# A change to a kernel

A Trainium2 kernel in raw Bass. Each change is traced through the code before it is run; then its result is given, and at the end why.

## The inputs

From the reference program:

~~~python
kernel_name = 'mk_vit_tower_d2_tok_img1024_r4_d17c4e'
~~~

The reference program's inputs, by name, type and shape:

~~~text
x: float32 [16, 3, 96, 96]
L0_tok_W: float32 [256, 768]
L0_tok_b: float32 [256]
L0_tok_cls_token: float32 [1, 1, 256]
L0_tok_pos_embed: float32 [1, 37, 256]
L0_attn_W_kv: float32 [256, 64]
L0_attn_g_kv: float32 [64]
L0_attn_W_kdec: float32 [64, 256]
L0_attn_W_vdec: float32 [64, 256]
L0_attn_W_q: float32 [256, 128]
L0_attn_W_qdec: float32 [128, 256]
L0_attn_W_krope: float32 [256, 512]
L0_attn_W_qrope: float32 [128, 512]
L0_attn_W_o: float32 [256, 256]
L0_ffn_shared_up: float32 [1, 256, 1024]
L0_ffn_shared_down: float32 [1, 1024, 256]
L0_ffn_routed_up: float32 [8, 256, 1024]
L0_ffn_routed_down: float32 [8, 1024, 256]
L0_ffn_router_w: float32 [256, 8]
L1_attn_w_in: float32 [256, 256]
L1_attn_w_x: float32 [256, 96]
L1_attn_w_dt: float32 [64, 256]
L1_attn_b_dt: float32 [256]
L1_attn_A_log: float32 [256, 16]
L1_attn_Dp: float32 [256]
L1_ffn_gate_weight: float32 [64, 256]
L1_ffn_e_bias: float32 [64]
L1_ffn_w1: float32 [64, 128, 256]
L1_ffn_w2: float32 [64, 256, 128]
L1_ffn_w3: float32 [64, 128, 256]
L1_ffn_shared_gate: float32 [256, 256]
L1_ffn_shared_up: float32 [256, 256]
L1_ffn_shared_down: float32 [256, 256]
~~~

## The kernel

This version passes the check below. Parts that the changes do not touch are left out, as marked.

~~~python
from contextlib import ExitStack
import numpy as np
import concourse.bass as bass
from concourse import mybir
F32 = mybir.dt.float32
BF16 = mybir.dt.bfloat16
ALU = mybir.AluOpType
ACT = mybir.ActivationFunctionType
AX = mybir.AxisListType
P = 128
B = 16
T = 37
NT = B * T
NTILE = -(-NT // P)
ROWS = [min(P, NT - P * t) for t in range(NTILE)]
NPAD = NTILE * P
HALF = NT // 2
D = 256
# ... lines 19 to 31 left out
SCR_CB = (10 + 1 + 1 + 1 + 1 + 1 + 4 + 4 + 6 + 2) * NT
# ... lines 33 to 46 left out
NS = 16
# ... lines 48 to 50 left out
NR1, NGRP, TOPG, TOPK = 64, 8, 4, 8
CAP = 256
SCALE1 = 2.5
SLOTS1 = 2
ND1, NS1 = 40, 72
NLIST = ND1 + NS1
MC = 128
PAIRS_MAX = ND1 // 2
GROUP = 4
# ... lines 60 to 62 left out
LA_AT = 1 + 2 * NLIST
LT_AT = LA_AT + 1
# ... lines 65 to 67 left out
REMOVED = -3e38
def vit_tower(nc, A, out):
    ctx = ExitStack()
    with ctx:
# ... lines 72 to 75 left out
        PS = ctx.enter_context(nc.psum_tensor("PS", [P, 8, 512], F32))
# ... lines 77 to 79 left out
        stats = sb("stats", [P, NTILE, 6])
# ... lines 81 to 83 left out
        ident = sb("ident", [P, P])
# ... lines 85 to 88 left out
        before = sb("before", [P, 8, 8])
# ... lines 90 to 112 left out
        scratch = sb("scratch", [P, SCR])
# ... lines 114 to 182 left out
        r5 = sb("r5", [P, NTILE])
        cmp_gt = sb("cmp_gt", [P, NTILE, 8, 8])
        cmp_eq = sb("cmp_eq", [P, NTILE, 8, 8])
        rank = sb("rank", [P, NTILE, 8])
        BA = 4
        RING = 6
        (u, dt, dtu, spa, spb, bT, cT, inpT, rest, barA, hs, hc, du) = views(
            (P, (2, NT)), (P, (2, NT)), (P, (2, NT)), (P, (2, NT)), (P, (2, NT)),
            (NS, (NT,)), (NS, (NT,)), (NS, (NT,)), (96, (NT,)),
            (P, (BA, NT)), (P, (2, 2, NT)), (P, (RING, NT)), (P, (2, NT)))
        cb_sb = scratch[:, SCR_CB:SCR_CB + 2 * NT].rearrange("p (b n) -> p b n", b=2)
# ... lines 194 to 196 left out
        zerosb = sb("zerosb", [P, 512], BF16)
# ... lines 198 to 212 left out
        scores = sb("scores", [P, NTILE, NR1])
        sfc = sb("sfc", [P, NTILE, NR1])
        top8g = sb("top8g", [P, NTILE * NGRP, 8])
        gscore = sb("gscore", [P, NTILE, NGRP])
        tmp = sb("tmp", [P, NTILE, NR1])
        top8 = sb("top8", [P, NTILE, 8])
        chosen = sb("chosen", [P, NTILE, NR1])
        chosenb = sb("chosenb", [P, NTILE, NR1], BF16)
        gates1 = sb("gates1", [P, NTILE, NR1 + 2])
        validb = sb("validb", [P, NTILE], BF16)
# ... lines 223 to 232 left out
        lists = sb("lists", [1, LT_AT + 1], mybir.dt.int32)
# ... lines 234 to 282 left out
        barA_ready, ib_mm, cb_mm, scanned = sem("barA_ready"), sem("ib_mm"), sem("cb_mm"), sem("scanned")
        cb_ready, hcp_ready, pair_ready, pair_used = (sem(n) for n in ("cb_ready", "hcp_ready", "pair_ready", "pair_used"))
        hcg_ready = sem("hcg_ready")
        hc_ready, hc_used, yscan_mm = sem("hc_ready"), sem("hc_used"), sem("yscan_mm")
        sig_ready, choice_ready = sem("sig_ready"), sem("choice_ready")
# ... lines 288 to 295 left out
        wsp_in = [sem(f"wsp_in{q}") for q in range(GROUP)]
# ... lines 297 to 302 left out
        BY_POOL = (3, 7, 11)
        def low_product(eng, n):
            if n in BY_POOL:
                eng.wait_ge(hcg_ready, sum(k <= n for k in BY_POOL))
            else:
                eng.wait_ge(hc_ready, sum(k not in BY_POOL for k in range(n + 1)))
# ... lines 309 to 316 left out
        def _(sp):
# ... lines 318 to 322 left out
            sp.dma_start(ident[:, :], A["ident"]).then_inc(pos_in, 16)
# ... lines 324 to 360 left out
            with sp.Fori(0, iters0 - 1) as i:
                for s in range(SLOTS0):
                    e = sp.value_load(items[0:1, bass.ds(i * SLOTS0 + (SLOTS0 + s), 1)], min_val=1, max_val=E0 - 1)
# ... lines 364 to 376 left out
            for t in range(NTILE):
                sp.wait_ge(xn_ready, 3 * NTILE + t + 1)
                sp.dma_start(xg[t * P:t * P + ROWS[t], 0:D], xn[0:ROWS[t], t, :]).then_inc(xg_in, 16)
            def load_up(d, x, s):
                e = sp.value_load(lists[0:1, d], min_val=0, max_val=NR1 - 1)
# ... lines 382 to 387 left out
            def load_sparse(i, q):
                e = sp.value_load(lists[0:1, bass.ds(i * GROUP + (SE + q), 1)], min_val=0, max_val=NR1 - 1)
                sp.wait_ge(sy_mm, i * GROUP + (q + 1))
                sp.dma_start(wsp[:, q, :], A["w1"][e]).then_inc(wsp_in[q], 16)
            sp.wait_ge(route1_step, 3)
            first = [load_up(slice(DE + s, DE + s + 1), 2 + s, s) for s in range(SLOTS1)]
# ... lines 394 to 396 left out
            mixed = sp.value_load(lists[0:1, LA_AT:LA_AT + 1], min_val=1, max_val=NR1 // GROUP)
            total = sp.value_load(lists[0:1, LT_AT:LT_AT + 1], min_val=2, max_val=PAIRS_MAX - 1)
            sp.wait_ge(choice_ready, 2)
            sp.dma_start(xg[0:4 * P, D:XGW].rearrange("(t p) e -> p t e", p=P), gates1[:, 0:4, :]).then_inc(xg_in, 16)
            sp.dma_start(xg[4 * P:NT, D:XGW], gates1[0:ROWS[4], 4, :]).then_inc(xg_in, 16)
            with sp.Fori(0, mixed) as i:
# ... lines 403 to 408 left out
            with sp.Fori(mixed, total) as i:
# ... lines 410 to 413 left out
            for t in range(NTILE):
                if t == 0:
                    sp.wait_ge(acc_added, 3)
                sp.wait_ge(y1_taken, total * (3 * SLOTS1) + (12 + t // 2 + 1))
                sp.dma_start(out[t * P:t * P + ROWS[t], :], h[0:ROWS[t], t, :]).then_inc(out_done, 16)
# ... lines 419 to 424 left out
        def _(pool):
# ... lines 426 to 433 left out
            for u in range(2 * NG):
# ... lines 435 to 437 left out
                nc.gpsimd.tensor_tensor(prob[0:rows, u % PROBS, :, 0:rows], prob[0:rows, u % PROBS, :, 0:rows],
                                        rsum[0:rows, g % 2, 8 * x:8 * x + 8].unsqueeze(2).broadcast_to([rows, 8, rows]),
                                        ALU.mult).then_inc(p_ready, 1)
# ... lines 441 to 443 left out
            for t in range(NTILE):
                for k in range(K0):
                    nc.gpsimd.indirect_dma_start(
                        rows_by_expert, bass.IndirectOffsetOnAxis(ap=slots[0:ROWS[t], k, t:t + 1], axis=0),
                        xn[0:ROWS[t], t, :], None).then_inc(sorted_out, 16)
            pool.wait_ge(items_ready, 1)
            iters0 = pool.value_load(items[0:1, ITERS_AT:ITERS_AT + 1], min_val=2, max_val=PAIRS0 + 1)
# ... lines 451 to 455 left out
            before_last = [pool.value_load(items[0:1, BEFORE_LAST + s:BEFORE_LAST + s + 1], min_val=0,
                                           max_val=PAIRS0) for s in range(SLOTS0)]
# ... lines 458 to 464 left out
            def fetch(k):
                for t in range(NTILE):
                    nc.gpsimd.indirect_dma_start(
                        yg[0:ROWS[t], k, t, :], None, rows_by_expert,
                        bass.IndirectOffsetOnAxis(ap=slots[0:ROWS[t], k, t:t + 1], axis=0)).then_inc(yg_in[k][t], 16)
# ... lines 470 to 484 left out
            nc.gpsimd.tensor_tensor(rest[32:32 + NS, :], cT, c3[0:NS, :], ALU.subtract).then_inc(c_rest, 1)
            pool.wait_ge(c_part, 2)
            nc.gpsimd.tensor_tensor(rest[64:64 + NS, :], rest[32:32 + NS, :], c3[32:32 + NS, :], ALU.subtract).then_inc(c_rest, 1)
            pool.wait_ge(inp_part, 1)
            pool.wait_ge(c_rest, 2)
            nc.gpsimd.tensor_tensor(rest[32:32 + NS, :], inpT, inp3[0:NS, :], ALU.subtract).then_inc(inp_rest, 1)
            pool.wait_ge(c_part, 3)
            pool.wait_ge(inp_part, 2)
            nc.gpsimd.tensor_tensor(rest[64:64 + NS, :], rest[32:32 + NS, :], inp3[32:32 + NS, :], ALU.subtract).then_inc(inp_rest, 1)
            pool.wait_ge(inp_rest, 2)
            for n in range(NS):
                pool.wait_ge(cb_ready, n + 1)
                if n in BY_POOL:
                    pool.wait_ge(scanned, 2 * n + 1)
                    pool.wait_ge(hc_used, n - 2)
# ... lines 500 to 505 stand in the diff
                    else:
                        pool.wait_ge(pair_used, (n - 2) // 2)
                nc.gpsimd.tensor_tensor(hc[:, 3 + n % 3, :], hs[:, n % 2, 1, :], cb_sb[:, n % 2, :],
                                        ALU.mult).then_inc(hcp_ready, 1)
                if n % 2:
                    pool.wait_ge(hcp_ready, n + 1)
                    nc.gpsimd.tensor_tensor(hc[:, 3 + n % 3, :], hc[:, 3 + n % 3, :], hc[:, 3 + (n - 1) % 3, :],
                                            ALU.add).then_inc(pair_ready, 1)
            def passed():
                pool.sem_inc(pool_passed, 1)
                pool.wait_ge(pool_passed, 1)
# ... lines 517 to 522 left out
            mixed = pool.value_load(lists[0:1, LA_AT:LA_AT + 1], min_val=1, max_val=NR1 // GROUP)
# ... lines 524 to 526 left out
            with pool.Fori(0, mixed) as i:
# ... lines 528 to 539 left out
            for q in range(2):
                pool.wait_ge(acc_done[q], mixed * 32 + 16 * ZEROED)
                passed()
                pool.dma_start(acc_sb[:, q, 0:4, :], acc[q][0:4 * P, :].rearrange("(t p) d -> p t d", p=P)).then_inc(acc_in, 16)
                pool.dma_start(acc_sb[0:ROWS[4], q, 4, :], acc[q][4 * P:NT, :]).then_inc(acc_in, 16)
            for q in range(2):
                pool.wait_ge(xe1_in[q], mixed * 32 + 16)
        @block.scalar
        def _(act):
            steps = [0]
            def link(ins):
                steps[0] += 1
                ins.then_inc(act_step, 1)
                act.wait_ge(act_step, steps[0])
            def layernorm(l):
                act.wait_ge(var_ready, l + 1)
                nc.scalar.activation(std[:, :], mv[:, :, 1], ACT.Sqrt, bias=LN_EPS).then_inc(std_ready, 1)
                act.wait_ge(xT_mm, l + 1)
                nc.scalar.copy(xT[:, 1, :], PS[:, 2:4, :].rearrange("p b n -> p (b n)")[:, 0:NPAD]).then_inc(xT_hi, 1)
            layernorm(0)
# ... lines 560 to 634 left out
            layernorm(1)
# ... lines 636 to 643 left out
            iters0 = act.value_load(items[0:1, ITERS_AT:ITERS_AT + 1], min_val=2, max_val=PAIRS0 + 1)
# ... lines 645 to 679 left out
            nc.scalar.copy(bT.rearrange("p (b n) -> p b n", b=2), PS[0:NS, 4:6, 0:HALF]).then_inc(b_ready, 1)
            nc.scalar.copy(cT.rearrange("p (b n) -> p b n", b=2), PS[32:32 + NS, 4:6, 0:HALF]).then_inc(c_ready, 1)
            act.wait_ge(c_ready, 1)
            nc.scalar.copy(c3[0:NS, :], cT).then_inc(c_part, 1)
            act.wait_ge(a_ready, 1)
            act.wait_ge(ring_ready, 1)
            for n in range(NS):
                for c in range(2):
                    k = 2 * n + c
                    if k >= BA:
                        act.wait_ge(scanned, k - BA + 1)
# ... lines 691 to 695 left out
                if n == 0:
                    act.wait_ge(c_rest, 1)
                    nc.scalar.copy(c3[32:32 + NS, :], rest[32:32 + NS, :]).then_inc(c_part, 1)
                    act.wait_ge(inp_ready, 1)
                    nc.scalar.copy(inp3[0:NS, :], inpT).then_inc(inp_part, 1)
                    act.wait_ge(c_rest, 2)
                    nc.scalar.copy(c3[64:64 + NS, :], rest[64:64 + NS, :]).then_inc(c_part, 1)
                if n == 1:
                    act.wait_ge(inp_rest, 1)
                    nc.scalar.copy(inp3[32:32 + NS, :], rest[32:32 + NS, :]).then_inc(inp_part, 1)
                act.wait_ge(cb_mm, n + 1)
                if n >= 2:
                    low_product(act, n - 2)
                    act.wait_ge(hcp_ready, n - 1)
                nc.scalar.copy(cb_sb[:, n % 2, :], PS[:, 5:7, :].rearrange("p b n -> p (b n)")[:, 0:NT]).then_inc(cb_ready, 1)
                if n == 1:
                    act.wait_ge(inp_rest, 2)
                    nc.scalar.copy(inp3[64:64 + NS, :], rest[64:64 + NS, :]).then_inc(inp_part, 1)
# ... lines 714 to 728 left out
            mixed = act.value_load(lists[0:1, LA_AT:LA_AT + 1], min_val=1, max_val=NR1 // GROUP)
            total = act.value_load(lists[0:1, LT_AT:LT_AT + 1], min_val=2, max_val=PAIRS_MAX - 1)
            with act.Fori(0, mixed) as i:
                for s in range(2):
# ... lines 733 to 740 left out
                    for q in range(2):
                        act.wait_ge(sy_mm, hh * 2 + (GROUP + q + 1))
# ... lines 743 to 749 left out
        def _(dve):
            steps = [0]
            def step(ins):
                steps[0] += 1
                ins.then_inc(dve_step, 1)
            def settle():
                dve.wait_ge(dve_step, steps[0])
            def link(ins):
                step(ins)
                settle()
            def layernorm(l, with_stats=False):
                for t in range(0 if with_stats else NTILE):
                    step(nc.vector.bn_stats(stats[:, t, :], h[:, t, :]))
                settle()
                for t in range(NTILE):
                    last = nc.vector.bn_aggr(mv[:, t, :], stats[:, t, :])
                last.then_inc(var_ready, 1)
                dve.wait_ge(std_ready, l + 1)
                link(nc.vector.reciprocal(rstd[:, :], std[:, :]))
                for t in range(NTILE):
                    nc.vector.tensor_scalar(xn[:, t, :], h[:, t, :], mv[:, t, 0:1], rstd[:, t:t + 1],
                                            ALU.subtract, ALU.mult).then_inc(xn_ready, 1)
                dve.wait_ge(xT_mm, l + 1)
                nc.vector.tensor_copy(xT[:, 0, :], PS[:, 0:2, :].rearrange("p b n -> p (b n)")[:, 0:NPAD]).then_inc(xT_lo, 1)
            def rank_of(score):
                sj = score.unsqueeze(2).broadcast_to([P, NTILE, 8, 8])
                se = score.unsqueeze(3).broadcast_to([P, NTILE, 8, 8])
                step(nc.vector.tensor_tensor(cmp_gt[:, :, :, :], sj, se, ALU.is_gt))
                link(nc.vector.tensor_tensor(cmp_eq[:, :, :, :], sj, se, ALU.is_equal))
                link(nc.vector.tensor_tensor(cmp_eq[:, :, :, :].rearrange("p t e j -> p t (e j)"),
                                             cmp_eq[:, :, :, :].rearrange("p t e j -> p t (e j)"),
                                             before[:, :, :].rearrange("p e j -> p (e j)").unsqueeze(1).broadcast_to([P, NTILE, 64]),
                                             ALU.mult))
                link(nc.vector.tensor_tensor(cmp_gt[:, :, :, :], cmp_gt[:, :, :, :], cmp_eq[:, :, :, :], ALU.add))
                link(nc.vector.tensor_reduce(rank[:, :, :], cmp_gt[:, :, :, :], AX.X, ALU.add))
            nc.vector.memset(zerosb[:, :], 0.0).then_inc(dve_zeroed, 1)
# ... lines 786 to 802 left out
            nc.vector.reciprocal(rrms[:, :], rms[:, :]).then_inc(rrms_qc_ready, 1)
# ... lines 804 to 812 left out
            for unit in range(4):
                for part in range(3):
                    tile = 3 * unit + part
                    bank = 2 * (tile % 4)
# ... lines 817 to 849 left out
            def invert_sums(u):
# ... lines 851 to 858 left out
                nc.vector.reciprocal(rs, rs).then_inc(sums_ready, 1)
# ... lines 860 to 876 left out
            def over_e(v, n=8):
                return v[:, :].unsqueeze(2).broadcast_to([P, NTILE, n])
            link(nc.vector.tensor_reduce(r5[:, :], logits, AX.X, ALU.max))
            nc.vector.tensor_tensor(lg0[:, :, :], logits, over_e(r5), ALU.subtract).then_inc(route0_step, 1)
# ... lines 881 to 886 left out
            nc.vector.scalar_tensor_tensor(chosen0b[:, :, :], rank[:, :, :], float(K0), over_e(validb), ALU.is_lt,
                                           ALU.mult).then_inc(route0_step, 1)
# ... lines 889 to 896 left out
            step(nc.vector.tensor_scalar(sized[:, 0, :], tokens_of, float(TSS), None, ALU.is_gt))
            step(nc.vector.tensor_scalar(sized[:, 1, :], tokens_of, float(TSS), None, ALU.is_le))
            link(nc.vector.tensor_scalar(nitems[:, :], tokens_of, 0.0, None, ALU.is_gt))
            for k in range(1, CHUNKS):
                link(nc.vector.scalar_tensor_tensor(nitems[:, :], tokens_of, float(k * TS), nitems[:, :], ALU.is_gt, ALU.add))
            link(nc.vector.tensor_tensor(nitems2[:, :, :], sized[:, :, :],
                                         nitems[:, :].unsqueeze(1).broadcast_to([P, 2, 8]), ALU.mult))
            flat_upto = upto_items[:, :, :].rearrange("p s e -> p (s e)")
            flat_items = nitems2[:, :, :].rearrange("p s e -> p (s e)")
            link(nc.vector.tensor_tensor_scan(flat_upto, ones16[:, :], flat_items, 0.0, ALU.mult, ALU.add))
            link(nc.vector.tensor_tensor(first_slot[:, :, :], upto_items[:, :, :], nitems2[:, :, :], ALU.subtract))
            step(nc.vector.tensor_tensor(place2[:, :, :],
                                         place[0:1, 0:ITEMS0].rearrange("p (i s) -> p s i", s=SLOTS0)[:, 0:1, :].broadcast_to([1, 2, PAIRS0]),
                                         upto_items[0:1, :, 7:8].broadcast_to([1, 2, PAIRS0]), ALU.is_le))
            link(nc.vector.tensor_scalar(first_row[:, :, :], first_slot[:, :, :], float(TS), 1.0, ALU.mult, ALU.add))
            step(nc.vector.tensor_reduce(counts[:, 0:2], place2[:, :, :], AX.X, ALU.add))
            link(nc.vector.tensor_tensor(first_row[:, :, :], first_row[:, :, :], sized[:, :, :], ALU.mult))
# ... lines 914 to 916 left out
            link(nc.vector.tensor_tensor(slot_of[:, :, :], slot_of[:, :, :], chosen0b[:, :, :], ALU.mult))
            for t in range(NTILE):
                step(nc.vector.max(slots8[:, t, :], slot_of[:, t, :]))
            settle()
            nc.vector.tensor_scalar(slots[:, :, :], slots8[:, :, 0:K0].rearrange("p t k -> p k t"), -1.0, 0.0, ALU.add,
                                    ALU.max).then_inc(slots_ready, 1)
            link(nc.vector.tensor_tensor(item_cmp[:, :, :], flat_upto[0:1, :].unsqueeze(1).broadcast_to([1, NIT0, 16]),
                                         place[0:1, 0:NIT0].unsqueeze(2).broadcast_to([1, NIT0, 16]), ALU.is_lt))
            step(nc.vector.tensor_scalar(big_f[:, :], counts[:, 0:1], 1.0, None, ALU.max))
            link(nc.vector.tensor_reduce(item_e[:, :], item_cmp[:, :, :], AX.X, ALU.add))
            step(nc.vector.tensor_scalar(item_w[:, :], item_e[:, :], 8.0, -8.0, ALU.is_ge, ALU.mult))
            link(nc.vector.tensor_scalar(item_e[:, :], item_e[:, :], 15.0, 1.0, ALU.min, ALU.add))
            step(nc.vector.tensor_tensor(items[:, 0:NIT0], item_e[:, :], item_w[:, :], ALU.add))
            step(nc.vector.tensor_copy(items[:, BIG_AT:BIG_AT + 1], big_f[:, :]))
            link(nc.vector.tensor_scalar(big_f[:, :], big_f[:, :], 1.0, None, ALU.add))
            nc.vector.tensor_tensor(items[:, ITERS_AT:ITERS_AT + 1], big_f[:, :], counts[:, 1:2], ALU.max).then_inc(items_ready, 1)
            link(nc.vector.scalar_tensor_tensor(last_first[:, :], flat_items[0:1, :], 0.0,
                                                     first_slot[0:1, :, :].rearrange("p s e -> p (s e)"), ALU.is_gt, ALU.mult))
            link(nc.vector.tensor_reduce(counts[:, 0:1], last_first[:, :], AX.X, ALU.max))
            link(nc.vector.tensor_scalar(cmp_items[:, :, :], place[0:1, 0:ITEMS0].rearrange("p (i s) -> p s i", s=SLOTS0),
                                         counts[:, 0:1], None, ALU.is_le))
            link(nc.vector.tensor_reduce(before_last_f[:, :], cmp_items[:, :, :], AX.X, ALU.add))
            nc.vector.tensor_copy(items[:, BEFORE_LAST:BEFORE_LAST + SLOTS0], before_last_f[:, :]).then_inc(tail_ready, 1)
            for k in range(K0):
                link(nc.vector.tensor_tensor(rank[:, :, :], slot_of[:, :, :],
                                             slots8[:, :, k:k + 1].broadcast_to([P, NTILE, 8]), ALU.is_equal))
                link(nc.vector.tensor_tensor(rank[:, :, :], rank[:, :, :], p0[:, :, :], ALU.mult))
                link(nc.vector.tensor_reduce(gate_k[:, k, :], rank[:, :, :], AX.X, ALU.add))
            dve.wait_ge(y_taken, 2)
            for grp, tiles in enumerate(EARLY):
                dve.wait_ge(y_mm, grp + 1)
                for t in tiles:
                    last = nc.vector.tensor_tensor(h[0:ROWS[t], t, :], PS[0:ROWS[t], 4 + grp, (t % 2) * D:(t % 2 + 1) * D],
                                                   h[0:ROWS[t], t, :], ALU.add)
                last.then_inc(y_taken, 1)
            iters0 = dve.value_load(items[0:1, ITERS_AT:ITERS_AT + 1], min_val=2, max_val=PAIRS0 + 1)
            big = dve.value_load(items[0:1, BIG_AT:BIG_AT + 1], min_val=1, max_val=PAIRS0)
# ... lines 954 to 975 left out
            def add_late(t):
                dve.wait_ge(late_mm, t - LATE[0] + 1)
                step(nc.vector.tensor_tensor(h[0:ROWS[t], t, :], PS[0:ROWS[t], t - LATE[0], 0:D], h[0:ROWS[t], t, :], ALU.add))
                settle()
            for k in (1, 0):
                for t in range(NTILE):
# ... lines 982 to 984 left out
                    step(nc.vector.scalar_tensor_tensor(h[0:ROWS[t], t, :], yg[0:ROWS[t], k, t, :],
                                                        gate_k[0:ROWS[t], k, t:t + 1], h[0:ROWS[t], t, :],
                                                        ALU.mult, ALU.add))
                    settle()
                    if k == 0:
                        step(nc.vector.bn_stats(stats[:, t, :], h[:, t, :]))
            layernorm(2, with_stats=True)
            dve.wait_ge(a_exp, 1)
            nc.vector.tensor_scalar(a_neg[:, :, :], a_neg[:, :, :], -1.0, None, ALU.mult).then_inc(a_ready, 1)
# ... lines 994 to 999 left out
            nc.vector.tensor_scalar(spb, spb, DT_MAX - DT_MIN, DT_MIN, ALU.mult, ALU.add).then_inc(sp_max, 1)
# ... lines 1001 to 1004 left out
            for c in range(2):
                dve.wait_ge(sp_ln, c + 1)
                nc.vector.scalar_tensor_tensor(dt[:, c, :], spa[:, c, :], DT_MAX - DT_MIN, spb[:, c, :], ALU.mult,
# ... lines 1008 to 1010 left out
                nc.vector.tensor_tensor(dtu[:, c, :], dt[:, c, :], u[:, c, :], ALU.mult).then_inc(dtu_ready, 1)
            for c in range(2):
                last = nc.vector.tensor_scalar(du[:, c, :], u[:, c, :], d_p[:, c:c + 1], None, ALU.mult)
# ... lines 1014 to 1016 left out
            nc.vector.tensor_tensor(inpT.rearrange("p (b n) -> p b n", b=2), PS[0:NS, 6:8, 0:HALF],
                                    bT.rearrange("p (b n) -> p b n", b=2), ALU.mult).then_inc(inp_ready, 1)
            IB = PS[:, 3:5, :].rearrange("p b n -> p (b n)")[:, 0:NT]
            for n in range(NS):
                dve.wait_ge(ib_mm, n + 1)
                for c in range(2):
                    k = 2 * n + c
                    dve.wait_ge(barA_ready, k + 1)
                    if n >= 2 and c:
                        dve.wait_ge(hcp_ready, n - 1)
                    elif n >= 2:
                        low_product(dve, n - 2)
                    nc.vector.tensor_tensor_scan(hs[:, n % 2, c, :], barA[:, k % BA, :], IB, 0.0, ALU.mult, ALU.add).then_inc(scanned, 1)
                if n not in BY_POOL:
                    dve.wait_ge(cb_ready, n + 1)
                    dve.wait_ge(scanned, 2 * n + 1)
# ... lines 1033 to 1044 stand in the diff
                    nc.vector.tensor_tensor(hT1[:, slot, n * HALF:(n + 1) * HALF], silu_g[:, n, :], PS[:, 2 * n + 1, 0:HALF],
                                            ALU.mult).then_inc(hT_ready, 1)
            def add_output(x, gate, grps=(0, 1, 2)):
                for grp in grps:
                    tiles = YG[grp]
                    dve.wait_ge(y1_mm, x * 3 + (grp + 1))
                    dve.wait_ge(y1_taken, x * 3 + (grp + 1))
                    for t in tiles:
                        y = PS[0:ROWS[t], out_bank(x, grp), (t % 2) * D:(t % 2 + 1) * D]
                        if gate is None:
                            last = nc.vector.tensor_tensor(h[0:ROWS[t], t, :], y, h[0:ROWS[t], t, :], ALU.add)
                        else:
                            last = nc.vector.scalar_tensor_tensor(h[0:ROWS[t], t, :], y, gate(t), h[0:ROWS[t], t, :],
                                                                  ALU.mult, ALU.add)
                    last.then_inc(y1_taken, 1)
            for grp in range(3):
                nc.vector.memset(r5[:, grp:grp + 1], 0.0).then_inc(y1_taken, 1)
            dve.wait_ge(y1_taken, 3)
            dve.wait_ge(sig_ready, 1)
            link(nc.vector.tensor_tensor(sfc[:, :, :], scores[:, :, :],
                                         e_bias[:, :].unsqueeze(1).broadcast_to([P, NTILE, NR1]), ALU.add))
            for t in range(NTILE):
                for g in range(NGRP):
# ... lines 1068 to 1076 stand in the diff
                                         ALU.mult))
            for t in range(NTILE):
                step(nc.vector.max(top8[:, t, :], tmp[:, t, :]))
            settle()
# ... lines 1081 to 1089 stand in the diff
            link(nc.vector.tensor_scalar(active[:, 0:1], of_expert, float(MC), None, ALU.is_gt))
            link(nc.vector.tensor_tensor(active[:, 1:2], active[:, 1:2], active[:, 0:1], ALU.subtract))
            nc.vector.tensor_copy(activeb[:, :], active[:, :]).then_inc(route1_step, 1)
            dve.wait_ge(route1_mm, 3)
            link(nc.vector.tensor_copy(upto_n[:, :], PS[0:NR1, 7, 321:323]))
            nc.vector.tensor_scalar(onehot[:, 0:ND1], place[:, 0:ND1], upto_n[:, 0:1], active[:, 0:1], ALU.is_equal, ALU.mult)
            nc.vector.tensor_scalar(onehot[:, ND1:NLIST], place[:, :], upto_n[:, 1:2], active[:, 1:2], ALU.is_equal,
                                    ALU.mult).then_inc(route1_step, 1)
            dve.wait_ge(route1_mm, 4)
            cols = PS[0:1, 7, 323:323 + NLIST]
            nc.vector.tensor_scalar(lists[:, DE:DE + NLIST], cols, -1.0, 0.0, ALU.add, ALU.max).then_inc(route1_step, 1)
            step(nc.vector.memset(lists[:, 0:1], NR1 + 1))
            step(nc.vector.tensor_copy(lists[:, DCOL:DCOL + NLIST], cols))
            n_at = 323 + NLIST
            step(nc.vector.tensor_reduce(pairs_f[:, 0:1], PS[0:1, 7, n_at:n_at + PAIRS_MAX], AX.X, ALU.add))
            link(nc.vector.tensor_reduce(pairs_f[:, 1:2], PS[0:1, 7, n_at + PAIRS_MAX:n_at + PAIRS_MAX + NS1 // GROUP], AX.X, ALU.add))
            link(nc.vector.tensor_scalar(loops_f[:, 0:1], pairs_f[:, 1:2], 1.0, 1.0, ALU.max, ALU.add))
            link(nc.vector.scalar_tensor_tensor(loops_f[:, 1:2], pairs_f[:, 0:1], -1.0, loops_f[:, 0:1], ALU.add, ALU.max))
            step(nc.vector.tensor_scalar(lists[:, LA_AT:LA_AT + 1], loops_f[:, 0:1], -1.0, None, ALU.add))
# ... lines 1109 to 1120 stand in the diff
            step(nc.vector.memset(gates1[:, :, NR1 + 1:NR1 + 2], 1.0))
            nc.vector.scalar_tensor_tensor(gates1[:, :, 1:NR1 + 1], earlier, float(CAP), scores[:, :, :],
# ... lines 1123 to 1130 stand in the diff
            def match_items(at, hh):
                for q in range(2):
                    col = dve.value_load(lists[0:1, at(q)], min_val=0, max_val=NR1)
                    if q == 0 and hh is not None:
                        dve.wait_ge(l_mm, hh + 1)
                    nc.vector.tensor_tensor(
                        oh[:, q, :, :], iota1[:, :].unsqueeze(1).broadcast_to([P, NTILE, MC]),
                        posm1[:, :, bass.ds(col, 1)].broadcast_to([P, NTILE, MC]), ALU.is_equal).then_inc(oh_ready, 1)
            def rows_of_items(n):
                dve.wait_ge(l_mm, n)
                got = PS[:, 5, 0:6].rearrange("p (q c) -> p q c", q=2)
                nc.vector.tensor_reduce(found[:, :], got[:, :, 0:2], AX.X, ALU.add).then_inc(row_steps, 1)
# ... lines 1143 to 1153 stand in the diff
            dve.wait_ge(items1_in, 3 * 16)
            match_items(lambda q: slice(SCOL + q, SCOL + q + 1), None)
            add_output(2, it, (0,))
            before_it, it = gate_of(slice(1, 2)), gate_of(slice(2, 3))
            rows_of_items(1)
            hidden(3, 1, (0,))
# ... lines 1160 to 1165 stand in the diff
                    match_items(lambda q: bass.ds(i * GROUP + (SCOL + 2 * s + 2 + q), 1), hh)
                    before_it, it = gate_of(bass.ds(i * 2 + (2 + s), 1)), gate_of(bass.ds(i * 2 + (3 + s), 1))
                    hidden(x, s, (0,))
                    add_output(i * 2 + (3 + s), before_it, (1, 2))
                    hidden(x, s, (1,))
                    for q in range(2):
                        dve.wait_ge(acc_done[q], hh * 16 + 16 * (ZEROED - 1))
                    dve.wait_ge(idx_ready, hh + 1)
                    nc.vector.tensor_copy(idx_cur[:, s, :], idx_nxt[:, :]).then_inc(row_steps, 1)
                    dve.wait_ge(row_steps, hh * 2 + 2)
                    rows_of_items(hh + 2)
                    for q in range(2):
                        col = dve.value_load(lists[0:1, bass.ds(i * GROUP + (SCOL + 2 * s + q), 1)], min_val=0, max_val=NR1)
                        dve.wait_ge(ssilu_ready, hh * 2 + (q + 1))
                        nc.vector.tensor_copy(gate_cur[:, q:q + 1], xe1[:, s, q, bass.ds(col + D, 1)])
                        nc.vector.tensor_tensor(hTs[:, q, :], sgs[:, q, :], PS[:, 6 + q, 3 * MC:4 * MC], ALU.mult).then_inc(hTs_ready, 1)
                    add_output(x, it, (0,))
            with dve.Fori(mixed, total) as i:
                for s in range(2):
                    x = i * 2 + (4 + s)
                    before_it, it = gate_of(bass.ds(i * 2 + (2 + s), 1)), gate_of(bass.ds(i * 2 + (3 + s), 1))
                    hidden(x, s, (0,))
                    add_output(i * 2 + (3 + s), before_it, (1, 2))
                    hidden(x, s, (1,))
                    add_output(x, it, (0,))
            it = gate_of(bass.ds(total * 2 + 2, 1))
            dve.wait_ge(y1_taken, total * 6 + 13)
            for q in range(2):
                dve.wait_ge(acc_in, 64)
                nc.vector.tensor_tensor(h[:, 0:4, :], h[:, 0:4, :], acc_sb[:, q, 0:4, :], ALU.add).then_inc(acc_added, 1)
                nc.vector.tensor_tensor(h[0:ROWS[4], 4, :], h[0:ROWS[4], 4, :], acc_sb[0:ROWS[4], q, 4, :], ALU.add).then_inc(acc_added, 1)
                dve.wait_ge(acc_added, 2 * (q + 1))
            add_output(total * 2 + 3, it, (1, 2))
        @block.tensor
        def _(pe):
            mm = nc.tensor.matmul
            def keep_busy(bank, n):
                for _ in range(n):
                    mm(PS[:, bank, :], zerosb[:, 0:P], zerosb[:, :], start=True, stop=True)
            def transpose_xn(l, fill=0):
                for t in range(NTILE):
                    pe.wait_ge(xn_ready, NTILE * l + t + 1)
                    for c in range(2):
                        last = nc.tensor.transpose(PS[:, 2 * c + t // 4, (t % 4) * P:(t % 4 + 1) * P],
                                                   xn[:, t, c * P:(c + 1) * P], ident[:, :])
                last.then_inc(xT_mm, 1)
                keep_busy(7, fill)
                pe.wait_ge(xT_lo, l + 1)
                pe.wait_ge(xT_hi, l + 1)
            def half(n):
                return slice(n * HALF, (n + 1) * HALF)
            pe.wait_ge(dve_zeroed, 1)
            keep_busy(7, 7)
            def embed(k, t):
                return mm(PS[0:ROWS[t], t, 0:D], patches[:, k, t * P:t * P + ROWS[t]], wtok[:, k, :], start=k == 0, stop=k == KP - 1)
# ... lines 1221 to 1230 left out
            keep_busy(7, 16)
# ... lines 1232 to 1241 left out
            for t in range(NTILE):
                pe.wait_ge(kvrow_kvn_ready, t + 1)
                last = nc.tensor.transpose(PS[0:R_KV, 4 + t // 4, (t % 4) * P:(t % 4 + 1) * P], kvrow[:, t, :], ident[:, :])
# ... lines 1245 to 1247 left out
            for u in range(4):
                p = u // 2
                for part in range(3):
                    tile = 3 * u + part
                    bank, m = 2 * (tile % 4), 2 * p + part - 1
# ... lines 1253 to 1256 left out
                    for n in range(2):
                        if u % 2 == 0:
                            last = mm(PS[:, bank + n, 0:HALF], wqa[:, m, :] if part else wqb[:, p, :], qc[:, half(n)], start=True, stop=True)
                        else:
                            for c in range(2):
                                last = mm(PS[:, bank + n, 0:HALF], wkar[:, c, m, :] if part else wkbr[:, c, p, :], xT[:, c, half(n)],
                                          start=c == 0, stop=part == 0 and c == 1)
                            if part:
                                last = mm(PS[:, bank + n, 0:HALF], wkac[:, m, :], kvn[:, half(n)], start=False, stop=True)
# ... lines 1266 to 1271 left out
            def scores_of(g, m):
                c0, rows = GROUPS[g]
                for ab in range(2):
                    for j in range(4):
                        r = slice(32 * j, 32 * j + 32)
# ... lines 1277 to 1387 left out
            for grp, tiles in enumerate(EARLY):
                pe.wait_ge(y_taken, grp + 1)
                for t in tiles:
                    for f in range(FT0):
                        if t == 0:
                            pe.wait_ge(gelu_done, f + 1)
                        last = mm(PS[0:ROWS[t], 4 + grp, (t % 2) * D:(t % 2 + 1) * D],
                                  hT0[:, f, t * P:t * P + ROWS[t]], w0dn[:, SHARED, f, :], start=f == 0, stop=f == FT0 - 1)
                last.then_inc(y_mm, 1)
            def transpose_item(s, width):
                for j, n in enumerate(PART[width]):
                    for c in range(2):
                        last = nc.tensor.transpose(PS[:, 7, c * TS + j * HS:c * TS + j * HS + n],
                                                   xe[0:n, s, j * D + c * P:j * D + (c + 1) * P], ident[0:n, 0:n])
                last.then_inc(xeT_mm, 1)
            pe.wait_ge(items_ready, 1)
            iters0 = pe.value_load(items[0:1, ITERS_AT:ITERS_AT + 1], min_val=2, max_val=PAIRS0 + 1)
            big = pe.value_load(items[0:1, BIG_AT:BIG_AT + 1], min_val=1, max_val=PAIRS0)
            pe.wait_ge(xe_in[0], 16)
            transpose_item(0, TS)
            def item_pair(i, width):
                for s in range(SLOTS0):
# ... lines 1410 to 1428 left out
                    for c in range(2):
                        pe.wait_ge(yT_ready, i * (SLOTS0 * 2) + (2 * s + c + 1))
                        for j, n in enumerate(PART[width]):
                            last = nc.tensor.transpose(PS[0:n, 6, j * D + c * P:j * D + (c + 1) * P],
                                                       yT[:, c, j * HS:j * HS + n], ident[:, :])
# ... lines 1434 to 1439 left out
            for t in LATE:
                for f in range(FT0):
                    last = mm(PS[0:ROWS[t], t - LATE[0], 0:D], hT0[:, f, t * P:t * P + ROWS[t]], w0dn[:, SHARED, f, :],
# ... lines 1443 to 1448 left out
            for k in range(2):
                for e in range(2):
                    last = mm(PS[:, 5, k * 2 * NS:(k + 1) * 2 * NS], w_inT[:, e, k * P:(k + 1) * P], w_x[:, e, R_DT:R_DT + 2 * NS],
# ... lines 1452 to 1457 left out
            for t in range(1, NTILE):
                pe.wait_ge(yg_in[0][t], 16)
                keep_busy(7, 4)
# ... lines 1461 to 1480 left out
            for k in range(2):
                pe.wait_ge(dtu_ready, k + 1)
                for n in range(2):
                    last = mm(PS[0:NS, 6 + n, 0:HALF], a_neg[:, k, :], dtu[:, k, half(n)], start=k == 0, stop=k == 1)
            last.then_inc(g_mm, 1)
            pe.wait_ge(u_ready, 2)
            for bank in range(3):
                mm(PS[:, bank, :], zerosb[:, 0:P], zerosb[:, :], start=True, stop=False, skip_group_check=True)
            def add_to_y(src, c):
                for t in range(NTILE):
                    last = mm(PS[0:ROWS[t], t // 2, (t % 2) * D + c * P:(t % 2) * D + (c + 1) * P],
                              src[:, t * P:t * P + ROWS[t]], ident[:, :], start=False, stop=False, skip_group_check=True)
                return last
            def broadcast(bank, row, n, done, row_of=sel):
                mm(PS[:, bank, 0:512], row_of[:, n, :], row[:, 0:512], start=True, stop=True)
                mm(PS[:, bank + 1, 0:NT - 512], row_of[:, n, :], row[:, 512:NT], start=True, stop=True).then_inc(done, 1)
            def add_products(n):
                low_product(pe, n)
                add_to_y(hc[:, n % 3, :], 0).then_inc(hc_used, 1)
                if n % 2:
                    pe.wait_ge(pair_ready, (n + 1) // 2)
                    add_to_y(hc[:, 3 + n % 3, :], 1).then_inc(pair_used, 1)
            for n in range(NS):
                if n:
                    pe.wait_ge(scanned, 2 * n)
                if n < 2:
# ... lines 1507 to 1510 left out
                    if n == 0:
                        pe.wait_ge(du_ready, 1)
                        for c in range(2):
                            add_to_y(du[:, c, :], c)
                else:
                    pe.wait_ge(inp_part, 3)
                    broadcast(3, inp3, n, ib_mm)
                if n:
                    pe.wait_ge(cb_ready, n)
                else:
                    pe.wait_ge(c_part, 3)
                broadcast(5, c3, n, cb_mm)
# ... lines 1523 to 1533 stand in the diff
                    last = mm(PS[:, 7, NR1 * t:NR1 * (t + 1)], xT[:, c, t * P:(t + 1) * P], gw1[:, c, :], start=c == 0, stop=c == 1)
            last.then_inc(route1_mm, 1)
            def expert_up(s, halves=(0, 1)):
                for n in halves:
                    for j in range(2):
                        for c in range(2):
                            w = (2 * j + c) * F1
                            last = mm(PS[:, 2 * n + j, 0:HALF], w1s[:, s, w:w + F1], xT[:, c, half(n)], start=c == 0, stop=c == 1)
                    last.then_inc(gu_mm, 1)
            def expert_down(s, x, grps=(0, 1, 2)):
                for grp in grps:
# ... lines 1545 to 1547 left out
                    for t in tiles:
                        last = mm(PS[0:ROWS[t], out_bank(x, grp), (t % 2) * D:(t % 2 + 1) * D],
                                  hT1[:, s, t * P:t * P + ROWS[t]], w1s[:, s, 4 * F1:4 * F1 + D], start=True, stop=True)
# ... lines 1551 to 1559 left out
            pe.wait_ge(choice_ready, 1)
            for t in range(NTILE):
                last = mm(PS[0:NR1, 7, 320:321], chosenb[:, t, :], validb[:, t:t + 1], start=t == 0, stop=t == NTILE - 1)
# ... lines 1563 to 1568 left out
            mm(PS[0:1, 7, n_at:n_at + PAIRS_MAX], numbers[:, 2:3],
               onehot[:, 0:ND1].rearrange("p (i s) -> p i s", s=2)[:, :, 0], start=True, stop=True)
            mm(PS[0:1, 7, n_at + PAIRS_MAX:n_at + PAIRS_MAX + NS1 // GROUP], numbers[:, 2:3],
               onehot[:, ND1:NLIST].rearrange("p (i s) -> p i s", s=GROUP)[:, :, 0], start=True, stop=True).then_inc(route1_mm, 1)
# ... lines 1573 to 1575 left out
            for t in range(NTILE):
                for s in range(t):
                    mm(PS[:, 7, NR1 * t:NR1 * (t + 1)], onesb[:, :], chosenb[:, s, :], start=s == 0, stop=False)
                last = mm(PS[:, 7, NR1 * t:NR1 * (t + 1)], upperb[:, :], chosenb[:, t, :], start=t == 0, stop=True)
            last.then_inc(route1_mm, 1)
            mixed = pe.value_load(lists[0:1, LA_AT:LA_AT + 1], min_val=1, max_val=NR1 // GROUP)
            total = pe.value_load(lists[0:1, LT_AT:LT_AT + 1], min_val=2, max_val=PAIRS_MAX - 1)
            def transpose_rows(hh, s, q):
                pe.wait_ge(xe1_in[q], hh * 16 + 16)
                pe.wait_ge(ysp_ready, hh * 2 + (q + 1))
                for c in range(2):
                    last = nc.tensor.transpose(PS[:, 6 + q, c * MC:(c + 1) * MC], xe1[:, s, q, c * P:(c + 1) * P], ident[:, :])
# ... lines 1588 to 1608 left out
            pe.sem_inc(sy_mm, GROUP)
# ... lines 1610 to 1622 left out
            with pe.Fori(0, mixed) as i:
# ... lines 1624 to 1639 left out
            with pe.Fori(mixed, total) as i:
                for s in range(2):
# ... lines 1642 to 1644 left out
                    pe.wait_ge(idx_ready, mixed * 2 + 1)
# ... lines 1646 to 1649 left out
            expert_down(SLOTS1 - 1, total * 2 + 3, (1, 2))
def shape_constants():
# ... lines 1652 to 1659 left out
    for j in range(4):
        for odd in range(2):
            r = slice(32 * j + 16 * (1 - odd), 32 * j + 16 * (1 - odd) + 16)
            ropet[r, odd] = ropet[r, 4 + odd] = np.cos(fr).T
            ropet[r, 2 + odd] = np.sin(fr).T
    sel_f = np.zeros((NS, 2, P), f)
    sel_f[[0, 1], [0, 1]] = 1
    sel = np.zeros((3, 32, NS, P), bf)
    sel[:, np.arange(NS), np.arange(NS)] = 1
    sel = sel.reshape(96, NS, P)
    before = np.broadcast_to(np.tril(np.ones((8, 8), f), -1), (P, 8, 8))
# ... lines 1671 to 1677 left out
    return dict(validb=valid.astype(bf), upto=np.triu(np.ones((NR1, NR1), f)).astype(bf),
# ... lines 1679 to 1682 left out
                ident=np.eye(P, dtype=f), identb=np.eye(P, dtype=f).astype(bf),
# ... lines 1684 to 1702 left out
    I = {k: np.asarray(v) for k, v in inputs.items()}
# ... lines 1704 to 1756 left out
~~~

## The check

Each version is built for the chip and then run in the instruction-level simulator with its race detector on. The run must end, and the outputs must be finite and agree with the reference within bounds. A version can fail by a data race, a semaphore race, a deadlock, NaN or inf, wrong values, a read of memory that it has not written, or a refusal by the build. The simulator fills memory that was never written with NaN and refuses most reads of bytes that still belong to an earlier tile. The race detector takes semaphore waits and drains, with what follows from them, as order. Queue order serves between TensorE's matmuls and transposes, except in the row-tile case below; on another engine it does not order a compute instruction's write after an earlier compute instruction's read, whatever the distance. It also counts as data races, when nothing orders them, two engines on one PSUM bank and 32-partition quadrant, reads included; two matmuls from different row tiles of one tiling mode into one bank and quadrant; and two Pool instructions in which different Q7 cores both read or both write the same 16 partitions, the cores being counted from each operand's start partition. A wait on an engine's compute instruction covers its earlier compute instructions. Most reads of SBUF or PSUM bytes last written under another tensor's name are refused, padding included.

## Change 1, to the kernel above

~~~diff
--- before.py
+++ after.py
@@ -500,6 +500,8 @@
                     nc.gpsimd.tensor_tensor(hc[:, n % 3, :], hs[:, n % 2, 0, :], cb_sb[:, n % 2, :],
                                             ALU.mult).then_inc(hcg_ready, 1)
                 pool.wait_ge(scanned, 2 * n + 2)
+                if n == NS - 1:
+                    break
                 if n >= 3:
                     if n % 2:
                         pool.wait_ge(pair_ready, (n - 1) // 2)
@@ -1033,12 +1035,16 @@
                     if n >= 3:
                         dve.wait_ge(hc_used, n - 2)
                     nc.vector.tensor_tensor(hc[:, n % 3, :], hs[:, n % 2, 0, :], cb_sb[:, n % 2, :], ALU.mult).then_inc(hc_ready, 1)
-            dve.wait_ge(yscan_mm, 1)
-            for t in range(NTILE):
-                step(nc.vector.tensor_tensor(h[0:ROWS[t], t, :], PS[0:ROWS[t], t // 2, (t % 2) * D:(t % 2 + 1) * D],
+            dve.wait_ge(scanned, 2 * NS)
+            dve.wait_ge(pair_ready, NS // 2 - 1)
+            nc.vector.tensor_tensor(hc[:, 3 + (NS - 1) % 3, :], hs[:, (NS - 1) % 2, 1, :], cb_sb[:, (NS - 1) % 2, :],
+                                    ALU.mult).then_inc(hc_ready, 1)
+            for t in range(NTILE):
+                dve.wait_ge(yscan_mm, t // 2 + 1)
+                link(nc.vector.tensor_tensor(h[0:ROWS[t], t, :], PS[0:ROWS[t], t // 2, (t % 2) * D:(t % 2 + 1) * D],
                                              h[0:ROWS[t], t, :], ALU.add))
-            settle()
-            layernorm(3)
+                step(nc.vector.bn_stats(stats[:, t, :], h[:, t, :]))
+            layernorm(3, with_stats=True)
             def hidden(x, slot, halves=(0, 1)):
                 for n in halves:
                     dve.wait_ge(silu_ready, x * 2 + (n + 1))
@@ -1068,9 +1074,15 @@
                     step(nc.vector.max(top8g[:, t * NGRP + g, :], sfc[:, t, 8 * g:8 * g + 8]))
             settle()
             link(nc.vector.tensor_tensor(gscore[:, :, :].rearrange("p t g -> p (t g)"), top8g[:, :, 0], top8g[:, :, 1], ALU.add))
-            rank_of(gscore[:, :, :])
             hidden(0, 0)
-            link(nc.vector.tensor_scalar(gscore[:, :, :], rank[:, :, :], float(TOPG), None, ALU.is_lt))
+            for t in range(NTILE):
+                step(nc.vector.max(top8[:, t, :], gscore[:, t, :]))
+            settle()
+            link(nc.vector.memset(top8[:, :, TOPG:8], -REMOVED))
+            for t in range(NTILE):
+                step(nc.vector.match_replace(rank[:, t, :], top8[:, t, :], gscore[:, t, :], REMOVED))
+            settle()
+            link(nc.vector.tensor_scalar(gscore[:, :, :], rank[:, :, :], REMOVED, None, ALU.is_equal))
             link(nc.vector.tensor_tensor(tmp[:, :, :].rearrange("p t (g e) -> p (t g) e", g=NGRP),
                                          sfc[:, :, :].rearrange("p t (g e) -> p (t g) e", g=NGRP),
                                          gscore[:, :, :].rearrange("p t g -> p (t g)").unsqueeze(2).broadcast_to([P, NTILE * NGRP, 8]),
@@ -1081,9 +1093,12 @@
             for t in range(NTILE):
                 step(nc.vector.match_replace(tmp[:, t, :], top8[:, t, :], tmp[:, t, :], REMOVED))
             settle()
-            link(nc.vector.tensor_scalar(chosen[:, :, :], tmp[:, :, :], REMOVED, None, ALU.is_equal))
-            nc.vector.tensor_copy(chosenb[:, :, :], chosen[:, :, :]).then_inc(choice_ready, 1)
-            step(nc.vector.tensor_tensor(scores[:, :, :], scores[:, :, :], chosen[:, :, :], ALU.mult))
+            nc.vector.tensor_scalar(chosenb[:, :, :], tmp[:, :, :], REMOVED, None, ALU.is_equal).then_inc(choice_ready, 1)
+            link(nc.vector.scalar_tensor_tensor(scores[:, :, :], tmp[:, :, :], REMOVED, scores[:, :, :], ALU.is_equal, ALU.mult))
+            link(nc.vector.tensor_reduce(r5[:, :], scores[:, :, :], AX.X, ALU.add))
+            link(nc.vector.tensor_scalar(r5[:, :], r5[:, :], 1e-20, None, ALU.add))
+            link(nc.vector.reciprocal(r5[:, :], r5[:, :]))
+            link(nc.vector.tensor_scalar(r5[:, :], r5[:, :], SCALE1, None, ALU.mult))
             dve.wait_ge(route1_mm, 2)
             of_expert = PS[0:NR1, 7, 320:321]
             step(nc.vector.tensor_scalar(active[:, 1:2], of_expert, 0.0, None, ALU.is_gt))
@@ -1109,12 +1124,8 @@
             nc.vector.tensor_copy(lists[:, LT_AT:LT_AT + 1], loops_f[:, 1:2]).then_inc(lists_ready, 1)
             add_output(0, None)
             hidden(1, 1)
-            link(nc.vector.tensor_reduce(r5[:, :], scores[:, :, :], AX.X, ALU.add))
+            link(nc.vector.tensor_tensor(scores[:, :, :], scores[:, :, :], over_e(r5, NR1), ALU.mult))
             add_output(1, None, (0,))
-            link(nc.vector.tensor_scalar(r5[:, :], r5[:, :], 1e-20, None, ALU.add))
-            link(nc.vector.reciprocal(r5[:, :], r5[:, :]))
-            link(nc.vector.tensor_tensor(scores[:, :, :], scores[:, :, :], over_e(r5, NR1), ALU.mult))
-            link(nc.vector.tensor_scalar(scores[:, :, :], scores[:, :, :], SCALE1, None, ALU.mult))
             dve.wait_ge(route1_mm, 5)
             earlier = PS[:, 7, 0:NTILE * NR1].rearrange("p (t e) -> p t e", t=NTILE)
             step(nc.vector.memset(gates1[:, :, 0:1], 0.0))
@@ -1123,8 +1134,6 @@
                                            ALU.is_lt, ALU.mult).then_inc(choice_ready, 1)
             dve.wait_ge(choice_ready, 2)
             dve.wait_ge(lists_ready, 1)
-            mixed = dve.value_load(lists[0:1, LA_AT:LA_AT + 1], min_val=1, max_val=NR1 // GROUP)
-            total = dve.value_load(lists[0:1, LT_AT:LT_AT + 1], min_val=2, max_val=PAIRS_MAX - 1)
             def gate_of(at):
                 col = dve.value_load(lists[0:1, at], min_val=0, max_val=NR1 + 1)
                 return lambda t: gates1[0:ROWS[t], t, :][:, bass.ds(col, 1)]
@@ -1143,11 +1152,11 @@
                 dve.wait_ge(row_steps, n * 2 - 1)
                 nc.vector.scalar_tensor_tensor(idx_nxt[:, :], got[:, :, 2], negslot[:, 0:1], found[:, :], ALU.mult,
                                                ALU.add).then_inc(idx_ready, 1)
-            before_it, it = gate_of(slice(0, 1)), gate_of(slice(1, 2))
             hidden(2, 0, (0,))
-            add_output(1, before_it, (1, 2))
+            add_output(1, None, (1, 2))
+            it = gate_of(slice(1, 2))
             hidden(2, 0, (1,))
-            step(nc.vector.tensor_tensor(chosen[:, :, :], chosen[:, :, :], over_e(validb, NR1), ALU.mult))
+            step(nc.vector.scalar_tensor_tensor(chosen[:, :, :], tmp[:, :, :], REMOVED, over_e(validb, NR1), ALU.is_equal, ALU.mult))
             step(nc.vector.memset(posm1[:, :, 0:1], 0.0))
             settle()
             link(nc.vector.scalar_tensor_tensor(posm1[:, :, 1:NR1 + 1], earlier, 1.0, chosen[:, :, :], ALU.add, ALU.mult))
@@ -1160,6 +1169,8 @@
             add_output(2, before_it, (1, 2))
             hidden(3, 1, (1,))
             add_output(3, it, (0,))
+            mixed = dve.value_load(lists[0:1, LA_AT:LA_AT + 1], min_val=1, max_val=NR1 // GROUP)
+            total = dve.value_load(lists[0:1, LT_AT:LT_AT + 1], min_val=2, max_val=PAIRS_MAX - 1)
             with dve.Fori(0, mixed) as i:
                 for s in range(2):
                     hh, x = first_half(i, s), i * 2 + (4 + s)
@@ -1523,11 +1534,18 @@
                 if n >= 2:
                     add_products(n - 2)
             add_products(NS - 2)
-            add_products(NS - 1)
+            pe.wait_ge(hcp_ready, NS - 1)
+            add_to_y(hc[:, 3 + (NS - 2) % 3, :], 1)
+            low_product(pe, NS - 1)
+            add_to_y(hc[:, (NS - 1) % 3, :], 0)
+            pe.wait_ge(hc_ready, NS + 1 - len(BY_POOL))
             for bank in range(3):
-                last = mm(PS[:, bank, :], zerosb[:, 0:P], zerosb[:, :], start=False, stop=True, skip_group_check=True)
-            last.then_inc(yscan_mm, 1)
-            keep_busy(7, 24)
+                for t in (2 * bank, 2 * bank + 1):
+                    if t < NTILE:
+                        mm(PS[0:ROWS[t], t // 2, (t % 2) * D + P:(t % 2 + 1) * D], hc[:, 3 + (NS - 1) % 3, t * P:t * P + ROWS[t]],
+                           ident[:, :], start=False, stop=False, skip_group_check=True)
+                mm(PS[:, bank, :], zerosb[:, 0:P], zerosb[:, :], start=False, stop=True, skip_group_check=True).then_inc(yscan_mm, 1)
+            keep_busy(7, 13)
             transpose_xn(3, 4)
             for t in range(NTILE):
                 for c in range(2):
~~~

### Trace

1. The diff, hunk by hunk.
- Pool loop: after `wait_ge(scanned, 2n+2)`, n=15 breaks, so there is no 16th `hcp_ready` and no 8th `pair_ready`.
- DVE: it makes the n=15 upper product into `hc[:, 3]` and increments `hc_ready`. The h additions then wait `yscan_mm` per bank, and `bn_stats` is interleaved with them.
- Group choice: `rank_of` is replaced by max, memset and match_replace on `top8`, `rank` and `gscore`.
- Expert choice: `chosenb` comes straight from `tmp`, `scores` is masked from `tmp`, and the `r5` chain moves earlier with SCALE1 folded in.
- Later `scores` uses one multiplication. The `mixed`/`total` loads move down.
- `add_output(1, …, (1,2))` uses None, and `chosen` is made late from `tmp`.
- PE: products 14 and 15 are added separately. One closing matmul per bank increments `yscan_mm`, up to 3. keep_busy drops from 24 to 13.

2. Counts on Pool. `hcp_ready` reaches 15 (n=0..14), and `pair_ready` reaches 7 (n=1,3,…,13). Printed waits: ACT's `hcp_ready, n-1` peaks at 14, DVE's likewise at 14, and PE's new wait is `NS - 1` = 15. `add_products` is called at most with 14, which is even, so its last `pair_ready` wait is for n=13, value 7. Pool's `pair_used` waits peak at (14-2)//2 = 6, and PE gives 7. No printed wait asks for an increment that was removed.

3. `hc_ready`. The loop gives 16-3 = 13 and the new product makes 14. PE waits `NS + 1 - len(BY_POOL)` = 14. `low_product(pe, 15)` asks 13, which is the n=15 low product. All come from DVE in queue order. The counts agree.

4. Is slot 3 free when DVE writes it? 3+15%3 = 3. Its last writer is Pool n=12, and its last Pool reader is the n=13 pair addition, `hc[4] += hc[3]`, whose increment is `pair_ready` 7. DVE waits 7. PE last read slot 3 for the pair of n=9, `pair_used` 5. Pool waited (12-2)//2 = 5 before n=12, so that read lies behind `pair_ready` 7 as well. Both hazards are ordered.

5. Operands of that product. `hs[:, 1, 1]` is scan 32, waited by `scanned, 2 * NS`. `cb_sb[:, 1]` was waited by `cb_ready, 16` inside the n=15 branch, since 15 is not in BY_POOL. ACT makes no later printed copy into it. All operands are SBUF, which is legal on VectorE.

6. PE sums. Upper half: pairs through 13 are added in add_products. Product 14 lies in slot 3+14%3 = 5, added after `hcp_ready` 15. Product 15 comes from slot 3 with columns `(t%2)*D+P : (t%2+1)*D`, the c=1 half. Lower half: slot 15%3 = 0 holds product 15, and product 14 came from add_products. Every product enters exactly once. Slot 0 was rewritten after `hc_used` 13, the reader of n=12.

7. Bank finish. Bank 0 takes t=0,1, bank 1 takes t=2,3, and bank 2 takes t=4 only (5 < NTILE fails). Each closing matmul adds zeros and increments. DVE waits t//2+1 = 1,1,2,2,3. Could DVE read a bank PE still writes? While it reads bank 0, PE is on banks 1, 2, then 7; the bank 0 matmuls are complete since TensorE matmuls complete in order, as the Trainium skill's TensorE page says. Later `transpose_xn(3)` rewrites banks 0-3 only after `xn_ready`, which follows every h addition. No collision is left.

8. Does anything unseen wait `yscan_mm` at 1? Its value 1 now means only that bank 0 is closed, while PE still reads `hc` slot 3. Lines 517-522, 714-728 and 365-376 are left out. No printed line outside DVE's loop waits it, so this stays an uncertainty.

9. Statistics. `link` on h[t] completes before `bn_stats` of h[t]. The prior readers of `stats`, the bn_aggr of layernorm(2), are behind `var_ready` → ACT → `std_ready`. Prior h readers are behind `xn_ready` → `xT_mm`. layernorm(3) begins with settle(), covering the five stepped bn_stats. `mv` readers are ordered by the same chain. The h rows above 80 in tile 4 were read whole by the old layernorm too, and layernorm(2)'s statistics read them already.

10. Group choice. `max` on 8 elements matches the width already used for `top8g`. settle, then memset of `top8[:, :, 4:8]` to +3e38, linked. match_replace then finds only the four largest scores; no group score is 3e38. Output is `rank`, [P,8] per tile, same width as `gscore`. Settled before `is_equal REMOVED`, and that write to `gscore` follows its reader. `rank`'s last layer-0 reader was linked. Ties: the old code favoured the lower index. An equal fourth and fifth would need one replacement per listed value, the property the 8-of-64 selection also needs. Exact ties in valid fp32 rows are unlikely anyway. `top8` is rewritten by the later max only after the settle that follows match_replace.

11. `chosenb` is bf16 holding 0 or 1, exact. PE waits `choice_ready` 1, still one increment; the second comes at gates1. `scores` masking is in place with identical patterns, and the `sfc` reader was linked.

12. `r5`. The memsets of its columns are behind `y1_taken` 3. Reduce, add, reciprocal and times 2.5 are each linked. Nothing printed writes `r5` before `over_e(r5, NR1)`. The product s*(2.5/sum) equals the old value to rounding, and it is linked before the gates1 instruction reads `scores`.

13. Late `chosen`. Does `tmp` survive? Between the match_replace and this read no printed line writes `tmp`. The validb operand is bf16 broadcast, as with `chosen0b`. It is stepped and settled before posm1 reads it. The old early `chosen` had no reader other than the replaced ones.

14. Gate None. `lists[0]` is NR1+1 = 65, and `gates1[..., 65]` is memset to 1.0, so the old gate multiplied by one. The y1_mm and y1_taken waits are unchanged inside add_output (x=1, grp 1: 5). `it = gate_of(slice(1, 2))` is set before `add_output(2, it, (0,))`, and `before_it` is reassigned before its next use. `mixed` and `total` are first used by DVE in the Fori below, after `lists_ready`.

15. Deadlock pass. DVE at `pair_ready` 7 needs Pool n=13: scanned 28, cb_ready 14, `pair_ready` 6 and hcp 14. ACT's cb 14 needs hcp 12. None of these depends on DVE's last product. PE at `hc_ready` 14 needs only DVE. Pool's last wait, scanned 32, comes from DVE. No cycle.

16. Weighing. No fault was found in printed lines. The riskiest new access is DVE's write of `hc` slot 3, closed by `dve.wait_ge(pair_ready, NS // 2 - 1)`. What remains is an unseen `yscan_mm` user and slight rounding before routing. The forecast is a pass.

Verdict before the run: it passes the check (chance of passing: 84 in 100).

### Result

The version passed the check. It also gave the right result on a Trainium2 chip.

## Why change 1 passed

A near version failed with a data race:

~~~text
RaceCondition: Single-core race (core 0)
READ(scratch) without proper synchronization with prior op WRITE(scratch) which is DVE instruction #322, but this READ is only synchronized with DVE instructions through #321.
Prior Instruction I-2353 : DVE TensorScalarPtr wait:S[hcp_ready]>=14 out=[dt.float32@scratch_set+12432:[[22528, 128], [1, 592]]] in=[dt.float32@scratch_set+10064:[[22528, 128], [1, 592]], 0, dt.float32@PS_set+1536:[[4096, 128], [1, 592]]] op0=AluOpType.mult reverse0=False op1=AluOpType.add reverse1=False apply_transpose=False is_tensor_scalar_addr=False is_scalar_tensor_tensor=True is_tensor_tensor_scan=True negate_second_output=False  update:S[scanned]++1
[cut]
~~~

From that version to this one:

~~~diff
--- before.py
+++ after.py
@@ -1036,4 +1036,5 @@
                         dve.wait_ge(hc_used, n - 2)
                     nc.vector.tensor_tensor(hc[:, n % 3, :], hs[:, n % 2, 0, :], cb_sb[:, n % 2, :], ALU.mult).then_inc(hc_ready, 1)
+            dve.wait_ge(scanned, 2 * NS)
             dve.wait_ge(pair_ready, NS // 2 - 1)
             nc.vector.tensor_tensor(hc[:, 3 + (NS - 1) % 3, :], hs[:, (NS - 1) % 2, 1, :], cb_sb[:, (NS - 1) % 2, :],
~~~

The last upper product moves from Pool to VectorE, where it reads `hs[:, (NS - 1) % 2, 1, :]`, the output of the 32nd scan. Before the change Pool waited `pool.wait_ge(scanned, 2 * n + 2)`, 32 at n = 15, before reading it. On VectorE the n = 15 branch waits only `scanned` 31 for its low product, which covers the c = 0 scan. `dve.wait_ge(scanned, 2 * NS)` supplies 32.

The near version lacks exactly that line. Its message names a `scratch` read synchronized with DVE only through #321 against a write by #322. The prior instruction is the scan that waits `hcp_ready` at 14, which is n = 15, c = 1. The reader is cut from the message, but the new product is very likely it. `pair_ready` 7 does not help: it ends with Pool's n = 13 pair, so scan 32 is not behind it.

The deciding rule is that queue order does not make a same-engine read-after-write safe. The Trainium skill's VectorE page states it, and the message agrees. That page also says one intervening DVE op removed the stale read in its measurements. The low product stands between here, so chip harm from the near version is open: not run.

Slot 3 of `hc` is separately closed by `pair_ready` 7, behind which lies Pool's read of the n = 12 product.

The trace in hindsight. The forecast was right. Step 5 decided it: it ties `hs[:, 1, 1]` to scan 32 and to `scanned, 2 * NS`, the one line absent from the near version. Step 16 instead ranks the write of `hc` slot 3 as riskiest; that hazard is real and step 4 closes it soundly. Steps 8 and 16 left an unseen `yscan_mm` user open, resting on left-out lines, and step 10 left exact ties open. The simulator pass settles both doubts for the tested inputs. The chip run gave the right result, which does not prove every schedule.

To carry over. When a product moves from one engine to the engine that computes its input, check that the old cross-engine wait is replaced by a wait that covers the last producing instruction, or by an explicit drain, since a neighbouring wait one count lower (31 against 32 here) and queue order do not cover it.
